# A change to a kernel

A Trainium2 kernel in raw Bass. Each change is traced through the code before it is run; then its result is given, and at the end why.

## The inputs

From the reference program:

~~~python
kernel_name = 'mk_flamingo_gated_d1_seqx_r4_56dd21'
~~~

The reference program's inputs, by name, type and shape:

~~~text
x: float32 [4, 512, 256]
ctx_768: float32 [4, 1601, 192]
g_xattn: float32 [1]
g_ffn: float32 [1]
L0_xattn_Wq: float32 [256, 256]
L0_xattn_bq: float32 [256]
L0_xattn_Wk: float32 [192, 256]
L0_xattn_bk: float32 [256]
L0_xattn_Wv: float32 [192, 256]
L0_xattn_bv: float32 [256]
L0_xattn_W1: float32 [256, 512]
L0_xattn_b1: float32 [512]
L0_xattn_W2: float32 [512, 256]
L0_xattn_b2: float32 [256]
L0_ffn_Wg_s: float32 [512, 256]
L0_ffn_Wu_s: float32 [512, 256]
L0_ffn_Wd_s: float32 [256, 512]
L0_ffn_Wg: float32 [8, 512, 256]
L0_ffn_Wu: float32 [8, 512, 256]
L0_ffn_Wd: float32 [8, 256, 512]
L0_ffn_Wr: float32 [8, 256]
L0_ffn_rb: float32 [8]
~~~

## The kernel

This version passes the check below. Parts that the changes do not touch are left out, as marked.

~~~python
from contextlib import ExitStack
import numpy as np
import concourse.bass as bass
from concourse import mybir
ALU = mybir.AluOpType
ACT = mybir.ActivationFunctionType
AX = mybir.AxisListType
F32 = mybir.dt.float32
F32R = mybir.dt.float32r
I32 = mybir.dt.int32
U32 = mybir.dt.uint32
P = 128
B, N, D = 4, 512, 256
M, C = 1601, 192
H, HD = 16, 16
F1 = 512
E = 8
DMA_RING = 4096
EPS = 1e-5
SCALE = HD ** -0.5
NT = N // P
# ... lines 22 to 28 stand in the diff
FK = F2 // P
TOP = 2
NBLK = (TOP * B * N - E) // P + E
NXB = 4
EARLY = 9
SLOTS = TOP * B * N
COMBINED = 4
# ... lines 36 to 38 left out
LAST = slice(TT - NT, TT)
# ... lines 40 to 44 left out
NR = 3
# ... lines 46 to 49 left out
ROWS = 64
VW = HD + 1
# ... lines 52 to 56 left out
    at = COMBINED * (i - (EARLY + NBLK + 3))
    return range(at, at + COMBINED) if 0 <= at < TT else range(0)
def ends():
    done = []
    for i in range(TT + NBLK + 2):
        t = tile_of(i - 2) if i >= 2 else None
        if t is not None and t in [c for j in range(i) for c in combines(j)]:
            done.append((t, "y_out", i - 1))
        done += [(t, "combined", t + 1) for t in combines(i) if t < EARLY or t + NBLK + 2 <= i]
    return done
def key_rows(mt):
    return min(P, M - mt * P)
def schedule():
# ... lines 70 to 78 left out
    def v_jobs(b):
        return [("V", b, g) for g in range(VJOBS)]
    chunks = [[] for _ in range(UNITS * MT)]
    ahead = []
    for u in range(1, UNITS):
        start = MT * (u - 1) - LEAD
        for n, chunk in enumerate(scores(u)):
# ... lines 86 to 91 left out
    for u in range(UNITS):
        b, hg = divmod(u, 4)
        at = {mt: others[MT * u + mt] for mt in range(MT)}
# ... lines 95 to 98 left out
        if hg == 0 and b > 0:
            for dt in range(2):
                at[4 + dt].append(("OT", b - 1, dt))
            for f, mt in enumerate((7, 8, 9, 11)):
                at[mt].append(("W1", b - 1, f))
            at[12].append(("W2", b - 1, 0))
        if hg == 1 and b > 0:
            at[0].append(("W2", b - 1, 1))
        if hg == 1 and b + 1 < B:
# ... lines 108 to 110 left out
        if hg == 2 and b + 1 < B:
            for mt, job in zip((0, 1, 3, 5, 6, 7, 8, 9, 11, 12), k_jobs(b + 1)[5:] + v_jobs(b + 1)):
                at[mt].append(job)
        if u == UNITS - 1:
            for n in range(B - 1):
# ... lines 116 to 121 left out
    parts = [k[6:7], k[7:8], q[1:2]] + [[("V", 0, g, i)] for g in range(VJOBS) for i in range(min(2, MT - 2 * g))]
    for n, pair in enumerate(scores(0)):
        early.append(pair)
        if n % 2 == 1 or n > 9:
            early += parts.pop(0) if parts else []
    for part in parts:
        early += part
    early += [("MX", 0)] + ahead
    b = B - 1
    last = ([("SUM", UNITS - 1), ("OT", b, 0), ("OT", b, 1)] + [("W1", b, f) for f in range(F1 // P)] +
            [("W2", b, 0), ("W2", b, 1)])
    return first, early, [(m // MT, m % MT, chunks[m], others[m]) for m in range(UNITS * MT)], last
def build(nc, I, O):
    with ExitStack() as whole:
        def kept(name, shape):
            return whole.enter_context(nc.sbuf_tensor(name, shape, F32))
        x1 = kept("x1", [P, TT, D])
        stats, mv = kept("stats", [P, TT, 6]), kept("mv", [P, TT, 2])
        veps, power, rstd = kept("veps", [P, TT]), kept("power", [P, TT]), kept("rstd", [P, TT])
        tg = kept("tg", [P, 2])
        ident = kept("ident", [P, P])
# ... lines 143 to 148 stand in the diff
        wgu_s = cold[:, 0:4 * F2].rearrange("p (k n) -> p k n", k=2)
        wd_s = cold[:, 4 * F2:4 * F2 + FK * D].rearrange("p (k n) -> p k n", k=FK)
# ... lines 151 to 157 stand in the diff
        rows = slice(k * P, (k + 1) * P)
        sp.dma_start(gu[:, k, 0:F2], I["WgT"][e, rows, :]).then_inc(done, 16)
        sp.dma_start(gu[:, k, F2:2 * F2], I["WuT"][e, rows, :]).then_inc(done, 16)
    sp.dma_start(down, I["WdT"][e].rearrange("(k p) n -> p k n", p=P)).then_inc(done, 16)
def rstd_on_pool(nc, pool, tiles, mv, veps, rstd, power, ready, at, done, before):
    n = tiles.stop - tiles.start
    pool.wait_ge(ready, at)
    nc.gpsimd.tensor_scalar(veps[:, tiles], mv[:, tiles, 1], EPS, None, ALU.add).then_inc(done, 1)
# ... lines 166 to 172 stand in the diff
                      if item[0] != "S" and (item[0] != "V" or item[3] == 0)]
    order = before + [job for _, _, _, jobs in steps for job in jobs] + last_jobs
    place = {job: n for n, job in enumerate(order)}
    pairs = [item for item in early if item[0] == "S"] + [pair for _, _, chunk, _ in steps for pair in chunk]
    pair_at = {pair: n for n, pair in enumerate(pairs)}
    ring = list(before)
    for u, mt, _, jobs in steps:
# ... lines 180 to 182 left out
    ring_at = {user: n for n, user in enumerate(ring)}
    def bank(user):
        return ring_at[user] % NR
# ... lines 186 to 188 left out
    by_act = [job for job in order if job[0] in ("XT", "V", "OT", "W1")]
    by_dve = [job for job in order if job[0] not in ("XT", "V", "OT", "W1")]
    leading = [job for job in order if job[0] in ("Q", "K")]
    freed = {job: n + 1 for jobs in (by_act, by_dve) for n, job in enumerate(jobs)}
    hi_count = {job: n + 1 for n, job in enumerate(leading)}
    def count(job):
        return place[job] + 1
    with ExitStack() as ctx:
        def sb(name, shape, dt=F32):
            return ctx.enter_context(nc.sbuf_tensor(name, shape, dt))
        def sem(name):
            return ctx.enter_context(nc.semaphore(name))
        s_ps = ctx.enter_context(nc.psum_tensor("s_ps", [P, NSP, 2, 512], F32))
        ring_ps = ctx.enter_context(nc.psum_tensor("ring_ps", [P, NR, 512], F32))
# ... lines 203 to 215 stand in the diff
        kc = parts[:, 4 * N:4 * (N + MP)].rearrange("p (t c n) -> p t c n", t=2, c=2).bitcast(F32R)
        vp = sb("vp", [P, 2, MT, H, VW])
        kst = [sb(f"kst{i}", [P, 2, MP], F32R) for i in range(NKB)]
        qst = [sb(f"qst{i}", [P, 2, N], F32R) for i in range(NKB)]
        warm = sb("warm", [P, TT])
        mpart = sb("mpart", [P, 2, 2, NT, 4])
        mx = sb("mx", [P, 4, NT])
# ... lines 223 to 225 left out
        rden = sb("rden", [P, NT, 4])
        onT = sb("onT", [P, NT, H, HD])
        onc = sb("onc", [P, 2, N])
        h1 = sb("h1", [P, F1 // P, N])
        gb2 = sb("gb2", [P, D])
        x_loaded, w_loaded = [sem(f"x_loaded{b}") for b in range(B)], sem("w_loaded")
        qk_loaded = sem("qk_loaded")
# ... lines 233 to 239 stand in the diff
        hi_ready = sem("hi_ready")
        xn_ready = sem("xn_ready")
        s_full, s_free = sem("s_full"), sem("s_free")
        job_full, free_act, free_dve = sem("job_full"), sem("free_act"), sem("free_dve")
        dve_part = sem("dve_part")
        stack_loaded = [sem(f"stack_loaded{i}") for i in range(NKB)]
        row_loaded = [sem(f"row_loaded{i}") for i in range(NKB)]
        mx_ready = sem("mx_ready")
        st_full, exp_done, pv_done, pv_free = sem("st_full"), sem("exp_done"), sem("pv_done"), sem("pv_free")
        xn2_ready = sem("xn2_ready")
        ws_loaded = sem("ws_loaded")
        stats_ready, stats2_ready = sem("stats_ready"), sem("stats2_ready")
# ... lines 252 to 258 stand in the diff
        block = ctx.enter_context(nc.Block())
        @block.sync
        def _(sp):
            def load_x(b):
# ... lines 263 to 274 stand in the diff
            for dst, r0, r1 in ((c0, 0, P), (c1, P, C)):
# ... lines 276 to 283 stand in the diff
                                 ).then_inc(half_loaded, 16)
                sp.wait_ge(free_dve, freed["Q", 0, 0])
                for c, part in ((0, 0), (1, 0), (2, 1)):
                    sp.dma_start(qst[0][c:P:4].bitcast(F32), qc[0:64, 0, part, :].bitcast(F32)
                                 ).then_inc(half_loaded, 16)
                sp.wait_ge(free_dve, freed["K", 0, 0, 3])
                for c, part in ((0, 0), (1, 1), (2, 0)):
                    sp.dma_start(kst[0][c:P:4, :, rest].bitcast(F32), kc[0:64, 0, part, rest].bitcast(F32)
                                 ).then_inc(stack_loaded[0], 16)
            def load_stacks(u):
                b, hg = divmod(u, 4)
                sp.wait_ge(free_dve, max(freed["K", b, hg // 2, 3], freed["Q", b, hg // 2]))
                if u >= NKB:
                    sp.wait_ge(st_full, 4 * MT * (u - NKB + 1))
                rows, dt = slice(64 * (hg % 2), 64 * (hg % 2) + 64), hg // 2
                for c, k_part, q_part in ((0, 0, 0), (1, 1, 0), (2, 0, 1)):
                    sp.dma_start(kst[u % NKB][c:P:4].bitcast(F32), kc[rows, dt, k_part, :].bitcast(F32)
                                 ).then_inc(stack_loaded[u % NKB], 16)
                    sp.dma_start(qst[u % NKB][c:P:4].bitcast(F32), qc[rows, dt, q_part, :].bitcast(F32)
                                 ).then_inc(stack_loaded[u % NKB], 16)
            def load_rows(u):
                sp.wait_ge(free_dve, freed["MX", u])
                sp.dma_start(qst[u % NKB][ROWS - 1:P:ROWS].rearrange("j p n -> j (p n)").bitcast(F32),
                             mneg[:].bitcast(F32)).then_inc(row_loaded[u % NKB], 16)
            sp.wait_ge(pool_ready, 3)
# ... lines 309 to 313 left out
            for b in range(2, B):
                load_x(b)
            for u in range(UNITS):
                b, hg = divmod(u, 4)
# ... lines 318 to 321 left out
                else:
                    sp.wait_ge(xn2_ready, NT * (B - 1))
                    sp.dma_start(rows_dram[0:LAST.start * P, :].rearrange("(t p) d -> p t d", p=P),
                                 xn2[:, 0:LAST.start, :]).then_inc(rows_stored, 16)
                if hg == 2 and b + 2 < B:
                    load_ctx(b + 2)
                if u == UNITS - 2:
                    sp.wait_ge(job_full, count(("V", B - 1, VJOBS - 1)))
                    load_expert(sp, I, E, wgu_s, wd_s, ws_loaded)
            sp.wait_ge(rows_stored, 16)
            sp.wait_ge(ws_loaded, 80)
        @block.gpsimd
        def _(pool):
            nc.gpsimd.memset(power[:], -0.5)
            nc.gpsimd.memset(ident[:], 0.0).then_inc(pool_ready, 1)
            pool.wait_ge(pool_ready, 1)
            nc.gpsimd.affine_select(out=ident[:], in_=ident[:], compare_op=ALU.not_equal, fill=1.0, base=0,
# ... lines 339 to 345 left out
            def make_rstd(b):
                rstd_on_pool(nc, pool, slice(b * NT, (b + 1) * NT), mv, veps, rstd, power, var_ready, first_at[b],
                             rstd_ready, 2 * b)
            def normalise(b):
                pool.wait_ge(rstd_ready, 2 * (b + 1))
                pool.wait_ge(job_full, count(("XT", b - 1, 1)))
                for t in range(NT):
                    i = b * NT + t
                    nc.gpsimd.tensor_scalar(xn[:, t, :], x1[:, i, :], mv[:, i, 0:1], rstd[:, i:i + 1],
                                            ALU.subtract, ALU.mult).then_inc(xn_ready, 1)
            def add_bias(b):
                pool.wait_ge(xn_ready, NT * (b + 1))
                pool.wait_ge(var_ready, first_at[b])
                for i in range(b * NT, (b + 1) * NT):
                    nc.gpsimd.tensor_tensor(x1[:, i, :], x1[:, i, :], gb2[:], ALU.add).then_inc(biased, 1)
            def second_norm(b):
                tiles = range(b * NT, (b + 1) * NT)
                rstd_on_pool(nc, pool, slice(b * NT, (b + 1) * NT), mv, veps, rstd, power, var_ready, second_at[b],
                             rstd_ready, 2 * (B + b))
                pool.wait_ge(rstd_ready, 2 * (B + b + 1))
                for t in tiles:
                    nc.gpsimd.tensor_scalar(xn2[:, t, :], x1[:, t, :], mv[:, t, 0:1], rstd[:, t:t + 1],
                                            ALU.subtract, ALU.mult).then_inc(xn2_ready, 1)
            make_rstd(0)
            pool.wait_ge(tanh_done, 1)
            pool.wait_ge(w_loaded, 16 * W_LOADS)
            nc.gpsimd.tensor_scalar(gb2[:], b2[:], tg[:, 0:1], None, ALU.mult).then_inc(gated, 1)
            pool.wait_ge(gated, 1)
            add_bias(0)
# ... lines 375 to 382 stand in the diff
                    add_bias(b + 2)
                if u == UNITS - 3:
                    for v in range(UNITS - NKB, UNITS):
                        pool.wait_ge(stack_loaded[v % NKB], stacks(v))
                    for done in range(B - 2):
                        second_norm(done)
                if u == UNITS - 2:
                    second_norm(B - 2)
# ... lines 391 to 404 stand in the diff
                             (b2[:], I["b2"].partition_broadcast(P)),
                             (gates[:, 0:1], I["g_xattn"].partition_broadcast(P)),
                             (gates[:, 1:2], I["g_ffn"].partition_broadcast(P)),
                             (wr[:], I["WrT"].rearrange("(k p) e -> p k e", p=P)),
                             (rb[:], I["rb"].partition_broadcast(P))):
                act.dma_start(dst, src).then_inc(w_loaded, 16)
            act.wait_ge(qk_loaded, 16 * QK_LOADS)
            nc.scalar.activation(warm[:], power[:], ACT.Identity)
            def take_pv(u):
                act.wait_ge(pv_done, MT * (u + 1))
                if u > 0:
                    act.wait_ge(job_full, count(("SUM", u - 1)))
                nc.scalar.activation(osb[:], pv_ps[:], ACT.Copy).then_inc(pv_free, 1)
            def take(job):
                kind, b = job[0], job[1]
                slot = ring_ps[:, bank(job)]
                if kind == "Q":
                    dt = job[2]
                    if dt == 0 and b > 0:
                        u = 4 * b - 1
                        act.wait_ge(stack_loaded[u % NKB], stacks(u))
                    act.wait_ge(job_full, count(job))
                    nc.scalar.activation(qc[:, dt, 0, :], slot, ACT.Identity, bias=bq[:, dt:dt + 1]
                                         ).then_inc(hi_ready, 1)
# ... lines 429 to 435 stand in the diff
                        act.wait_ge(job_full, count(("Q", b - 1, 1)))
                    act.wait_ge(job_full, count(job))
                    nc.scalar.activation(xnT[:, job[2], :], slot, ACT.Copy).then_inc(free_act, 1)
                elif kind == "V":
                    _, b, g = job
                    mts = min(2, MT - 2 * g)
                    w = key_rows(2 * g + mts - 1)
                    if b >= 2 and g == 0:
                        act.wait_ge(pv_done, 4 * MT * (b - 1))
                    act.wait_ge(job_full, count(job))
                    nc.scalar.activation(vp[0:w, b % 2, 2 * g:2 * g + mts, :, 0:HD],
                                         slot[0:w, 0:mts * D].rearrange("p (m h d) -> p m h d", h=H, d=HD), ACT.Copy
                                         ).then_inc(free_act, 1)
                elif kind == "OT":
# ... lines 450 to 456 stand in the diff
                        act.wait_ge(job_full, count(("W2", b - 1, 1)))
                    act.wait_ge(job_full, count(job))
                    nc.scalar.activation(h1[:, f, :], slot, ACT.Relu, bias=b1[:, f:f + 1]).then_inc(free_act, 1)
            for job in first:
                take(job)
            for job in before[len(first):]:
                take(job)
            act.wait_ge(w_loaded, 16 * W_LOADS)
            nc.scalar.activation(tg[:], gates[:], ACT.Tanh).then_inc(tanh_done, 1)
            def exp(idx):
# ... lines 467 to 471 left out
                nc.scalar.activation(probs[0:w, m % NPB, h, :], ring_ps[0:w, bank(("st", idx)), :], ACT.Exp,
# ... lines 473 to 489 left out
        def _(pe):
            def free_bank(user):
                if user is None:
                    return
                if user[0] == "st":
                    pe.wait_ge(exp_done, user[1] + 1)
                elif user in by_act:
# ... lines 497 to 514 stand in the diff
                slot = ring_ps[:, bank(job)]
                free_bank(bank_owner(job))
                kind = job[0]
                if kind == "XT":
                    _, b, dt = job
                    pe.wait_ge(xn_ready, NT * (b + 1))
                    for t in range(NT):
                        last = nc.tensor.transpose(slot[:, t * P:(t + 1) * P], xn[:, t, dt * P:(dt + 1) * P], ident[:])
                elif kind == "Q":
                    _, b, dt = job
                    pe.wait_ge(free_act, freed["XT", b, 1])
                    for k in range(2):
                        last = nc.tensor.matmul(slot, wq[:, k, dt * P:(dt + 1) * P], xnT[:, k, :],
                                                start=(k == 0), stop=(k == 1))
                elif kind == "K":
# ... lines 530 to 544 stand in the diff
                elif kind == "SUM":
                    pe.wait_ge(pv_free, job[1] + 2)
                    for t in range(NT):
                        last = nc.tensor.transpose(slot[:, t * P:(t + 1) * P], osb[:, t * P:(t + 1) * P], ident[:])
                elif kind == "OT":
                    _, b, dt = job
                    pe.wait_ge(free_dve, freed["SUM", 4 * b + 3])
                    heads = slice(dt * P // HD, (dt + 1) * P // HD)
                    for t in range(NT):
                        last = nc.tensor.transpose(slot[:, t * P:(t + 1) * P],
                                                   onT[:, t, heads, :].rearrange("p h d -> p (h d)"), ident[:])
                elif kind == "XT2":
                    _, b, k = job
                    pe.wait_ge(xn2_ready, NT * (b + 1))
                    for t in range(NT):
                        last = nc.tensor.transpose(slot[:, t * P:(t + 1) * P],
                                                   xn2[:, b * NT + t, k * P:(k + 1) * P], ident[:])
                elif kind == "LG":
                    b = job[1]
                    pe.wait_ge(free_dve, freed["XT2", b, 1])
                    for t in range(NT):
                        at = (b * NT + t) * P
                        for k in range(2):
                            last = nc.tensor.matmul(slot[:, t * E:(t + 1) * E], xn2T[:, k, at:at + P],
                                                    wr[:, k, :], start=(k == 0), stop=(k == 1))
                elif kind == "W1":
                    _, b, f = job
                    pe.wait_ge(free_act, freed["OT", b, 1])
                    for k in range(2):
                        last = nc.tensor.matmul(slot, w1[:, k, f * P:(f + 1) * P], onc[:, k, :],
                                                start=(k == 0), stop=(k == 1))
                elif kind == "W2":
                    _, b, half = job
                    pe.wait_ge(free_act, freed["W1", b, F1 // P - 1])
                    for i in range(2):
                        t = 2 * half + i
                        for k in range(F1 // P):
                            last = nc.tensor.matmul(slot[:, i * D:(i + 1) * D], h1[:, k, t * P:(t + 1) * P],
                                                    w2[:, k, :], start=(k == 0), stop=(k == F1 // P - 1))
                last.then_inc(job_full, 1)
            def score(pair):
# ... lines 586 to 593 left out
                for i in range(NT) if t == NT else (t,):
                    for j in range(2):
                        rows = slice(64 * j, 64 * j + ROWS - 1)
                        out = (s_ps[:, n % NSP, j, i * STAIL:(i + 1) * STAIL] if t == NT else
                               s_ps[:, n % NSP, j, 0:SFULL])
                        keys = slice(q * SFULL, MP if t == NT else (q + 1) * SFULL)
                        last = nc.tensor.matmul(out, qst[u % NKB][rows, p, i * P:(i + 1) * P],
                                                kst[u % NKB][rows, p, keys], start=True, stop=True)
                        if t < NT or i == NT - 1:
                            last.then_inc(s_full, 1)
            def st(idx):
# ... lines 605 to 610 left out
                rows = slice(64 * (h % 2), 64 * (h % 2) + ROWS)
                nc.tensor.matmul(ring_ps[0:w, bank(("st", idx)), :], kst[u % NKB][rows, h // 2, mt * P:mt * P + w],
                                 qst[u % NKB][rows, h // 2, :], start=True, stop=True).then_inc(st_full, 1)
            def pv(m):
                u, mt = divmod(m, MT)
                b, hg = divmod(u, 4)
                w = key_rows(mt)
                pe.wait_ge(exp_done, 4 * (m + 1))
                if mt == 0:
                    pe.wait_ge(free_act, freed["V", b, VJOBS - 1])
                    pe.wait_ge(pv_free, u + 1)
                values = vp[0:w, b % 2, mt].rearrange("p h o -> p (h o)")
                for h in range(4):
                    c0 = VW * (4 * hg + h)
                    c1 = min(c0 + 32, VW * H)
                    last = nc.tensor.matmul(pv_ps[32 * h:32 * h + c1 - c0, :], values[:, c0:c1],
# ... lines 627 to 633 stand in the diff
                    score(item)
                elif item[0] == "V":
                    half_value(item[2], item[3])
                else:
                    do(item)
            pe.wait_ge(free_dve, freed["MX", 0])
            pe.wait_ge(free_act, freed["V", 0, VJOBS - 1])
# ... lines 641 to 656 left out
            pv(MT * UNITS - 1)
            for job in last_jobs:
                do(job)
        @block.vector
        def _(dve):
            parts = [0]
            def own(ins):
# ... lines 664 to 672 stand in the diff
                for i in range(NT):
                    last = nc.vector.bn_stats(stats[:, i, :], x1[:, i, :])
                own(last)
                for i in range(NT):
                    last = nc.vector.bn_aggr(mv[:, i, :], stats[:, i, :])
                last.then_inc(var_ready, 1)
            def statistics(b, mt):
                if 1 <= mt <= NT:
                    dve.wait_ge(x_loaded[b], 16)
                    i = b * NT + mt - 1
                    nc.vector.bn_stats(stats[:, i, :], x1[:, i, :]).then_inc(stats_ready, 1)
                if mt == NT + 1:
                    dve.wait_ge(stats_ready, NT * b)
                    for t in range(b * NT, (b + 1) * NT):
                        last = nc.vector.bn_aggr(mv[:, t, :], stats[:, t, :])
                    last.then_inc(var_ready, 1)
            first_statistics()
            dve.wait_ge(qk_loaded, 16 * QK_LOADS)
            def normalise():
                dve.wait_ge(rstd_ready, 2)
                for t in range(NT):
                    nc.vector.tensor_scalar(xn[:, t, :], x1[:, t, :], mv[:, t, 0:1], rstd[:, t:t + 1],
                                            ALU.subtract, ALU.mult).then_inc(xn_ready, 1)
            def second_statistics(b, mt):
                i = b * NT + mt - 1
                if 1 <= mt <= NT:
                    dve.wait_ge(free_dve, freed["W2", b, 1])
                    nc.vector.bn_stats(stats[:, i, :], x1[:, i, :]).then_inc(stats2_ready, 1)
                if mt == NT + 1:
                    dve.wait_ge(stats2_ready, NT * (b + 1))
                    for t in range(b * NT, (b + 1) * NT):
                        last = nc.vector.bn_aggr(mv[:, t, :], stats[:, t, :])
                    last.then_inc(var_ready, 1)
            def top_of(pair):
# ... lines 707 to 716 left out
                if (p, t) == (1, NT):
                    dve.wait_ge(s_free, n + 1)
                    if u >= 1:
                        dve.wait_ge(job_full, count(("MX", u - 1)))
                    nc.vector.tensor_reduce(mx[:], mpart[:].rearrange("p j i t q -> p (j i) t q"), AX.X, ALU.max).then_inc(mx_ready, 1)
            def do(job):
                slot = ring_ps[:, bank(job)]
                kind = job[0]
                if kind in ("XT", "V", "OT", "W1"):
                    return
                dve.wait_ge(job_full, count(job))
                if kind == "LG":
                    at = job[1] * NT
                    nc.vector.tensor_tensor(logit[:, at:at + NT], slot[:, 0:NT * E].rearrange("p (t e) -> p t e", e=E),
                                            rb[:, None, :].to_broadcast([P, NT, E]), ALU.add
                                            ).then_inc(free_dve, 1)
                elif kind == "XT2":
                    _, b, k = job
                    nc.vector.tensor_copy(xn2T[:, k, b * N:(b + 1) * N], slot).then_inc(free_dve, 1)
                elif kind == "Q":
                    _, b, dt = job
                    dve.wait_ge(hi_ready, hi_count[job])
                    nc.vector.scalar_tensor_tensor(out=qc[:, dt, 1, :], in0=slot, scalar=bq[:, dt:dt + 1],
                                                   in1=qc[:, dt, 0, :].bitcast(F32), op0=ALU.add, op1=ALU.subtract
# ... lines 741 to 749 stand in the diff
                    u = job[1]
                    if u >= 1:
                        dve.wait_ge(row_loaded[(u - 1) % NKB], ROW_LOADS * ((u - 1) // NKB + 1))
                    nc.vector.tensor_scalar(mneg[:], slot[0:16, 0:P], -1.0, None, ALU.mult).then_inc(free_dve, 1)
                elif kind == "SUM":
                    u = job[1]
                    b, hg = divmod(u, 4)
                    if hg == 0 and b > 0:
                        dve.wait_ge(job_full, count(("OT", b - 1, 1)))
                    sums = slot.rearrange("p (t h j) -> p t h j", t=NT, h=4)
                    own(nc.vector.reciprocal(rden[:], sums[:, :, :, HD]))
                    nc.vector.tensor_tensor(onT[:, :, 4 * hg:4 * hg + 4, :], sums[:, :, :, 0:HD],
                                            rden[:, :, :, None].to_broadcast([P, NT, 4, HD]), ALU.mult
                                            ).then_inc(free_dve, 1)
                elif kind == "W2":
                    _, b, half = job
                    dve.wait_ge(biased, NT * (b + 1))
                    at = b * NT + 2 * half
                    nc.vector.scalar_tensor_tensor(out=x1[:, at:at + 2, :].rearrange("p t d -> p (t d)"), in0=slot,
                                                   scalar=tg[:, 0:1],
                                                   in1=x1[:, at:at + 2, :].rearrange("p t d -> p (t d)"),
                                                   op0=ALU.mult, op1=ALU.add).then_inc(free_dve, 1)
            normalise()
            for item in first + early:
                if item[0] == "S":
                    top_of(item)
                elif item[0] != "V":
                    do(item)
            for u, mt, chunk, jobs in steps:
                b, hg = divmod(u, 4)
# ... lines 780 to 785 left out
                if hg == 0 and b + 1 < B:
                    statistics(b + 1, mt)
                if hg == 3 and b > 0:
# ... lines 789 to 791 left out
def experts(nc, I, O, x1, stats, mv, veps, power, rstd, tg, ident, rows_dram, picked_dram, shared):
    xn2, xn2T, wgu_s, wd_s, wr, rb, logit = shared
    with ExitStack() as ctx:
        def sb(name, shape, dt=F32):
            return ctx.enter_context(nc.sbuf_tensor(name, shape, dt))
        def sem(name):
            return ctx.enter_context(nc.semaphore(name))
# ... lines 799 to 803 left out
        wd = sb("wd", [P, E, FK, D])
# ... lines 805 to 826 left out
        xb, xbT = sb("xb", [P, NXB, D]), sb("xbT", [P, 2, 2, P])
        ysb = sb("ysb", [P, NXB, D])
# ... lines 829 to 840 left out
        picked = wgu[:, 0:B].rearrange("p b k n -> p b (k n)").rearrange("p b (c t d) -> p b c t d", c=2, d=D)
# ... lines 842 to 858 left out
        picked_loaded = [sem(f"picked_loaded{b}") for b in range(B)]
# ... lines 860 to 863 left out
        def _(sp):
            for e in range(E):
                load_expert(sp, I, e, wgu[:, e], wd[:, e], w_e[e])
            for i in range(NXB):
                sp.wait_ge(y_stored[i], 16 * ((NBLK - 1 - i) // NXB + 1))
            for b in range(B):
                for c in range(2):
                    at = c * B * N + b * N
                    sp.dma_start(picked[:, b, c], picked_dram[at:at + N, :].rearrange("(t p) d -> p t d", p=P)
                                 ).then_inc(picked_loaded[b], 16)
            for t, last, count in ends():
                sp.wait_ge(y_out if last == "y_out" else combined, count)
                sp.dma_start(O["out"][t // NT, (t % NT) * P:(t % NT + 1) * P, :], x1[:, t, :]).then_inc(out_done, 16)
            sp.wait_ge(out_done, 16 * TT)
        @block.gpsimd
        def _(pool):
# ... lines 880 to 886 left out
            nc.gpsimd.iota(id_i[:], pattern=[[B * N, 2], [P, TT]], base=1, channel_multiplier=1).then_inc(consts, 1)
            nc.gpsimd.iota(trash_i[:], pattern=[[P, NBLK]], base=SLOTS + 1, channel_multiplier=1).then_inc(consts, 1)
            rstd_on_pool(nc, pool, LAST, mv, veps, rstd, power, ln, 1, sq, 0)
            def gather(r):
                if r >= NXB:
                    pool.wait_ge(t_full, r - NXB + 1)
                pool.indirect_dma_start(xb[:, r % NXB, :], None, rows_dram[:],
# ... lines 894 to 907 left out
        def _(act):
# ... lines 909 to 913 left out
            def take_ht(i):
# ... lines 915 to 917 left out
                nc.scalar.activation(hT[:, i % 2].rearrange("p k n -> p (k n)"), ht_ps[:, i % 2, :],
                                     ACT.Copy).then_inc(ht_copied, 1)
            for i in range(JOBS + 1):
                if i < JOBS:
                    silu(i)
                if i == 0:
                    act.wait_ge(xn2_ready, NT)
                    act.dma_start(rows_dram[LAST.start * P:LAST.stop * P, :].rearrange("(t p) d -> p t d", p=P),
# ... lines 926 to 932 left out
        def _(pe):
            owners = {}
            def turn_last():
                pe.wait_ge(xn2_ready, NT)
                for k, bank in enumerate((t_ps, y_ps)):
                    for t in range(NT):
                        last = nc.tensor.transpose(bank[:, t * P:(t + 1) * P],
                                                   xn2[:, LAST.start + t, k * P:(k + 1) * P], ident[:])
# ... lines 941 to 965 left out
            def turn_block(r):
# ... lines 967 to 969 left out
                for k in range(2):
                    last = nc.tensor.transpose(t_ps[:, k * P:(k + 1) * P], xb[:, r % NXB, k * P:(k + 1) * P], ident[:])
# ... lines 972 to 994 left out
            def turn_hidden(i):
# ... lines 996 to 998 left out
                for k in range(FK):
                    last = nc.tensor.transpose(ht_ps[:, i % 2, k * P:(k + 1) * P], h_sb[:, i % 2, k * P:(k + 1) * P],
                                               ident[:])
                last.then_inc(ht_full, 1)
            def down(i):
# ... lines 1004 to 1007 left out
                for k in range(FK):
                    w = wd_s[:, k, :] if tile_of(i) is not None else wd[:, bass.ds(owners[r], 1), k, :]
                    last = nc.tensor.matmul(y_ps[:, 0:D], hT[:, i % 2, k, :], w, start=(k == 0), stop=(k == FK - 1))
# ... lines 1011 to 1029 left out
        def _(dve):
# ... lines 1031 to 1036 left out
            for t in last_tiles:
                last = nc.vector.bn_stats(stats[:, t, :], x1[:, t, :])
            own(last)
            for t in last_tiles:
                last = nc.vector.bn_aggr(mv[:, t, :], stats[:, t, :])
            last.then_inc(ln, 1)
            dve.wait_ge(sq, 2)
            for t in last_tiles:
                nc.vector.tensor_scalar(xn2[:, t, :], x1[:, t, :], mv[:, t, 0:1], rstd[:, t:t + 1],
                                        ALU.subtract, ALU.mult).then_inc(xn2_ready, 1)
# ... lines 1047 to 1051 left out
            nc.vector.tensor_scalar(rows_f[:], count_f[:], float(P), None, ALU.mult)
            nc.vector.tensor_scalar(thr[:], count_f[:, 0:TT], float(P), None, ALU.mult)
            nc.vector.tensor_scalar(tri[:], tri_i[:], 0.0, None, ALU.is_gt)
            def take_last():
                dve.wait_ge(turned, 1)
                for k, bank in enumerate((t_ps, y_ps)):
                    nc.vector.tensor_copy(xn2T[:, k, LAST.start * P:LAST.stop * P], bank[:]).then_inc(xn2T_ready, 1)
# ... lines 1059 to 1078 left out
            def make_slots():
# ... lines 1080 to 1092 left out
                own(nc.vector.tensor_tensor(below[:], tri[:], nblk[:, None, :].to_broadcast([P, E, E]), ALU.mult))
                own(nc.vector.tensor_reduce(base[:], below[:], AX.X, ALU.add))
                own(nc.vector.tensor_scalar(base[:], base[:], float(P), None, ALU.mult))
# ... lines 1096 to 1098 left out
                for c in range(2):
                    own(nc.vector.tensor_tensor(pick[:], hot[:, c], pos[:], ALU.mult))
# ... lines 1101 to 1104 left out
                own(nc.vector.tensor_tensor(first_row[:], slot_f[:], lane[:], ALU.subtract))
            def make_hot(g):
# ... lines 1107 to 1109 left out
                tiles = slice(t, t + HOT)
# ... lines 1111 to 1114 left out
                nc.vector.tensor_tensor(hot_blk[:, c, tiles], in_blk[:],
                                        ids[:, c, tiles, None].to_broadcast([P, HOT, NCOL]), ALU.mult
                                        ).then_inc(hot_ready, 1)
            def make_lists():
                dve.wait_ge(held_full, 1)
                own(nc.vector.tensor_copy(held[:], t_ps[:, 3 * TT * E:3 * TT * E + NBLK]))
                own(nc.vector.tensor_scalar(second[:], held[:], float(B * N), float(-B * N), ALU.is_gt, ALU.mult))
# ... lines 1122 to 1128 left out
                own(nc.vector.scalar_tensor_tensor(out=pad[:], in0=held[:], scalar=0.0, in1=trash[:],
                                                   op0=ALU.is_equal, op1=ALU.mult))
# ... lines 1131 to 1133 left out
                own(nc.vector.tensor_scalar(gated[:], top[:, :, 0:2], tg[:, 1:2], None, ALU.mult))
            def hidden(i):
# ... lines 1136 to 1138 left out
                nc.vector.tensor_tensor(h_sb[:, i % 2, :], s_sb[:, i % 2, :], gu_ps[:, i % 2, 1, :],
                                        ALU.mult).then_inc(h_ready, 1)
# ... lines 1141 to 1145 left out
            def take_y(i):
                dve.wait_ge(y_full, i + 1)
                r, t = i - EARLY, tile_of(i)
                if t is not None:
                    if t >= EARLY and i + 2 > EARLY + NBLK + 3 + t // COMBINED:
                        dve.wait_ge(combined, t + 1)
                    nc.vector.scalar_tensor_tensor(out=x1[:, t, :], in0=y_ps[:, 0:D], scalar=tg[:, 1:2],
                                                   in1=x1[:, t, :], op0=ALU.mult, op1=ALU.add).then_inc(y_out, 1)
# ... lines 1154 to 1156 left out
                nc.vector.tensor_copy(ysb[:, r % NXB, :], y_ps[:, 0:D]).then_inc(y_out, 1)
            def combine(i):
                for c in range(2):
                    for t in combines(i):
# ... lines 1161 to 1165 left out
                        nc.vector.scalar_tensor_tensor(out=x1[:, t, :], in0=picked[:, t // NT, c, t % NT, :],
                                                       scalar=gated[:, t, c:c + 1], in1=x1[:, t, :], op0=ALU.mult,
# ... lines 1168 to 1189 left out
def turn(a, how):
    if how == "stacks":
        return by_stacks(a)
    if how == "stack columns":
        return by_stacks(a).reshape(-1, P).T
    if how == "columns":
        return a.reshape(-1, P).T
    return np.transpose(a, how) if how else a
_INS = {
# ... lines 1199 to 1205 stand in the diff
    "WgT": (("L0_ffn_Wg", "L0_ffn_Wg_s"), (0, 2, 1)), "WuT": (("L0_ffn_Wu", "L0_ffn_Wu_s"), (0, 2, 1)),
    "WdT": (("L0_ffn_Wd", "L0_ffn_Wd_s"), (0, 2, 1)),
    "WrT": ("L0_ffn_Wr", (1, 0)), "rb": ("L0_ffn_rb", None),
}
def kernel(**inputs):
    import concourse.bacc as bacc
    from concourse.bass_utils import run_bass_kernel_spmd
# ... lines 1213 to 1223 left out
    out = nc.dram_tensor("out_0", (B, N, D), F32, kind="ExternalOutput").ap()
# ... lines 1225 to 1227 left out
~~~

## The check

Each version is built for the chip and then run in the instruction-level simulator with its race detector on. The run must end, and the outputs must be finite and agree with the reference within bounds. A version can fail by a data race, a semaphore race, a deadlock, NaN or inf, wrong values, a read of memory that it has not written, or a refusal by the build. The simulator fills memory that was never written with NaN and refuses most reads of bytes that still belong to an earlier tile. The race detector takes semaphore waits and drains, with what follows from them, as order. Queue order serves between TensorE's matmuls and transposes, except in the row-tile case below; on another engine it does not order a compute instruction's write after an earlier compute instruction's read, whatever the distance. It also counts as data races, when nothing orders them, two engines on one PSUM bank and 32-partition quadrant, reads included; two matmuls from different row tiles of one tiling mode into one bank and quadrant; and two Pool instructions in which different Q7 cores both read or both write the same 16 partitions, the cores being counted from each operand's start partition. A wait on an engine's compute instruction covers its earlier compute instructions. Most reads of SBUF or PSUM bytes last written under another tensor's name are refused, padding included.

## Change 1, to the kernel above

~~~diff
--- before.py
+++ after.py
@@ -22,7 +22,7 @@
 TT = B * NT
 MT = (M + P - 1) // P
 MP = 1604
-KCH = MP // 4
+KCUT = (0, 402, 804, 1204, MP)
 VJOBS = (MT + 1) // 2
 UNITS = B * H // 4
 F2 = 512
@@ -143,6 +143,8 @@
         rows_dram = nc.dram_tensor("rows", (B * N, D), F32).ap()
         picked_dram = nc.dram_tensor("picked", (SLOTS + NBLK * P, D), F32).ap()
         parts = kept("parts", [P, 4 * (N + MP)])
+        with nc.sbuf_tensor("c0_lo", [P, MP], F32R) as c0_lo:
+            pass
         cold = kept("cold", [P, 2 * MP])
         xn2 = parts[:, 0:TT * D].rearrange("p (t d) -> p t d", d=D)
         xn2T = parts[:, TT * D:2 * TT * D].rearrange("p (k n) -> p k n", k=2)
@@ -151,7 +153,7 @@
         wr, rb = kept("wr", [P, 2, E]), kept("rb", [P, E])
         logit = kept("logit", [P, TT, E])
         shared = (xn2, xn2T, wgu_s, wd_s, wr, rb, logit)
-        attention(nc, I, x1, stats, mv, veps, power, rstd, tg, ident, rows_dram, parts, cold, shared)
+        attention(nc, I, x1, stats, mv, veps, power, rstd, tg, ident, rows_dram, parts, cold, c0_lo, shared)
         experts(nc, I, O, x1, stats, mv, veps, power, rstd, tg, ident, rows_dram, picked_dram, shared)
 def load_expert(sp, I, e, gu, down, done):
     for k in range(2):
@@ -166,7 +168,7 @@
     pool.wait_ge(done, before + 1)
     nc.gpsimd.tensor_tensor(rstd[:, tiles], veps[:, tiles], power[:, 0:n], ALU.pow).then_inc(done, 1)
 def attention(nc, I, x1, stats, mv, veps, power, rstd, tg, ident, rows_dram,
-              parts, cold, shared):
+              parts, cold, c0_lo, shared):
     xn2, xn2T, wgu_s, wd_s, wr, rb, logit = shared
     first, early, steps, last_jobs = schedule()
     before = first + [item[0:3] if item[0] == "V" else item for item in early
@@ -203,13 +205,19 @@
         pv_ps = ctx.enter_context(nc.psum_tensor("pv_ps", [P, 512], F32))
         gates = sb("gates", [P, 2])
         wq = sb("wq", [P, 2, D])
-        wk0, wk1 = sb("wk0", [P, D]), sb("wk1", [P, D])
-        wv0, wv1 = sb("wv0", [P, D]), sb("wv1", [P, D])
+        with nc.sbuf_tensor("w_rest", [P, 4 * D], F32R) as w_rest:
+            wk0_lo, wv0_lo, wk1_lo, wv1_lo = (w_rest[:, i * D:(i + 1) * D] for i in range(4))
+        w_kv = sb("w_kv", [P, 4 * D])
+        wk0, wv0, wk1, wv1 = (w_kv[:, i * D:(i + 1) * D] for i in range(4))
         bq, bk, b1 = sb("bq", [P, 2]), sb("bk", [P, 2]), sb("b1", [P, F1 // P])
         b2 = sb("b2", [P, D])
         w1 = sb("w1", [P, 2, F1])
         w2 = sb("w2", [P, F1 // P, D])
         c0, c1 = cold[:, 0:MP], cold[:, MP:2 * MP]
+        c0_hi, c1_both = sb("c0_hi", [P, MP], F32R), sb("c1_both", [P, MP], F32R)
+        wk0_hi, wv0_hi = sb("wk0_hi", [P, D], F32R), sb("wv0_hi", [P, D], F32R)
+        wk1_twice, wv1_twice = sb("wk1_twice", [P, D], F32R), sb("wv1_twice", [P, D], F32R)
+        bv = sb("bv", [P, 2])
         xn = sb("xn", [P, NT, D])
         xnT = sb("xnT", [P, 2, N])
         qc = parts[:, 0:4 * N].rearrange("p (t c n) -> p t c n", t=2, c=2).bitcast(F32R)
@@ -233,7 +241,8 @@
         ctx_loaded = sem("ctx_loaded")
         ctx_begun = sem("ctx_begun")
         half_loaded = sem("half_loaded")
-        padded = sem("padded")
+        ctx_hi, ctx_lo = sem("ctx_hi"), sem("ctx_lo")
+        w_hi, w_lo = sem("w_hi"), sem("w_lo")
         pool_ready = sem("pool_ready")
         var_ready, rstd_ready = sem("var_ready"), sem("rstd_ready")
         tanh_done = sem("tanh_done")
@@ -252,7 +261,7 @@
         biased = sem("biased")
         gated = sem("gated")
         rows_stored = sem("rows_stored")
-        QK_LOADS, W_LOADS = 5, 11
+        QK_LOADS, W_LOADS = 6, 12
         STACK_LOADS, ROW_LOADS = 16 * 6, 16
         def stacks(u):
             return STACK_LOADS * (u // NKB + 1) - (STACK_LOADS // 2 if u % NKB == 0 else 0)
@@ -263,12 +272,11 @@
                 sp.dma_start(x1[:, b * NT:(b + 1) * NT, :],
                              I["x"][b].rearrange("(t p) d -> p t d", p=P)).then_inc(x_loaded[b], 16)
             def load_ctx(b):
-                if b > 0:
-                    sp.wait_ge(job_full, count(("V", b - 1, VJOBS - 1)))
-                for dst, r0, r1 in ((c0, 0, P), (c1, P, C)):
-                    sp.dma_start(dst[0:r1 - r0, 0:M], I["ctxT"][b, r0:r1, :]).then_inc(ctx_loaded, 16)
-                    sp.dma_start(dst[0:r1 - r0, M:MP], I["ctxT"][b, r0:r1, 2 * M - MP:M]).then_inc(ctx_loaded, 16)
-            cut = 2 * KCH
+                sp.wait_ge(job_full, count(("V", b - 1, VJOBS - 1)))
+                for dst, r0, r1 in ((c0, 0, P), (c1[0:C - P], P, C), (c1[C - P:P], P, C)):
+                    sp.dma_start(dst[:, 0:M], I["ctxT"][b, r0:r1, :]).then_inc(ctx_loaded, 16)
+                    sp.dma_start(dst[:, M:MP], I["ctxT"][b, r0:r1, 2 * M - MP:M]).then_inc(ctx_loaded, 16)
+            cut = KCUT[2]
             sp.dma_start(c0[:, 0:cut], I["ctxT"][0, 0:P, 0:cut]).then_inc(ctx_begun, 16)
             sp.dma_start(c1[0:C - P, 0:cut], I["ctxT"][0, P:C, 0:cut]).then_inc(ctx_begun, 16)
             load_x(0)
@@ -276,8 +284,8 @@
                 sp.dma_start(dst[0:r1 - r0, cut:M], I["ctxT"][0, r0:r1, cut:M]).then_inc(ctx_loaded, 16)
                 sp.dma_start(dst[0:r1 - r0, M:MP], I["ctxT"][0, r0:r1, 2 * M - MP:M]).then_inc(ctx_loaded, 16)
             def load_first_stacks():
-                half = slice(0, 2 * KCH)
-                rest = slice(2 * KCH, MP)
+                half = slice(0, KCUT[2])
+                rest = slice(KCUT[2], MP)
                 sp.wait_ge(free_dve, freed["K", 0, 0, 1])
                 for c, part in ((0, 0), (1, 1), (2, 0)):
                     sp.dma_start(kst[0][c:P:4, :, half].bitcast(F32), kc[0:64, 0, part, half].bitcast(F32)
@@ -375,8 +383,32 @@
             make_rstd(1)
             normalise(1)
             add_bias(1)
+            def round_to(hi, raw, done):
+                nc.gpsimd.tensor_scalar(hi, raw, 1.0, None, ALU.mult).then_inc(done, 1)
+            def rest_of(lo, raw, hi, done):
+                nc.gpsimd.tensor_tensor(lo, raw, hi.bitcast(F32), ALU.subtract).then_inc(done, 1)
+            pool.wait_ge(job_full, count(("V", 0, VJOBS - 1)))
+            for raw, hi in ((wk0, wk0_hi), (wv0, wv0_hi), (wk1, wk1_twice), (wv1, wv1_twice)):
+                round_to(hi[:], raw, w_hi)
+            pool.wait_ge(w_hi, 4)
+            for raw, hi, lo, rows in ((wk0, wk0_hi, wk0_lo, P), (wv0, wv0_hi, wv0_lo, P),
+                                      (wk1, wk1_twice, wk1_lo, C - P), (wv1, wv1_twice, wv1_lo, C - P)):
+                rest_of(lo[0:rows], raw[0:rows], hi[0:rows, :], w_lo)
+            def part_ctx(b, q):
+                cols = slice(KCUT[q], KCUT[q + 1])
+                pool.wait_ge(ctx_loaded, 64 + 96 * b)
+                round_to(c0_hi[:, cols], c0[:, cols], ctx_hi)
+                round_to(c1_both[:, cols], c1[:, cols], ctx_hi)
+                pool.wait_ge(ctx_hi, 8 * (b - 1) + 2 * (q + 1))
+                rest_of(c0_lo[:, cols], c0[:, cols], c0_hi[:, cols], ctx_lo)
+                pool.wait_ge(ctx_lo, 8 * (b - 1) + 2 * q + 1)
+                rest_of(c1_both[C - P:P, cols], c1[C - P:P, cols], c1_both[C - P:P, cols], ctx_lo)
+                pool.wait_ge(ctx_lo, 8 * (b - 1) + 2 * (q + 1))
             for u in range(UNITS):
                 b, hg = divmod(u, 4)
+                if hg == 1 and b + 1 < B:
+                    for q in range(4):
+                        part_ctx(b + 1, q)
                 if hg == 3 and b + 2 < B:
                     make_rstd(b + 2)
                     normalise(b + 2)
@@ -391,14 +423,13 @@
         @block.scalar
         def _(act):
             for dst, src in ((wk0[:], I["Wk"][0:P, :]), (wk1[0:C - P, :], I["Wk"][P:C, :]),
-                             (bk[:], I["bk"]),
+                             (wk1[C - P:P, :], I["Wk"][P:C, :]), (bk[:], I["bk"]),
                              (wq[:], I["Wq"].rearrange("(k p) n -> p k n", p=P)),
                              (bq[:], I["bq"])):
                 act.dma_start(dst, src).then_inc(qk_loaded, 16)
             act.wait_ge(pool_ready, 1)
-            act.wait_ge(padded, 2)
             for dst, src in ((wv0[:], I["Wv"][0:P, :]), (wv1[0:C - P, :], I["Wv"][P:C, :]),
-                             (wv1[C - P:C - P + 1, :], I["bv"].partition_broadcast(1)),
+                             (wv1[C - P:P, :], I["Wv"][P:C, :]), (bv[:], I["bv"]),
                              (w1[:], I["W1"].rearrange("(k p) n -> p k n", p=P)),
                              (w2[:], I["W2"].rearrange("(k p) n -> p k n", p=P)),
                              (b1[:], I["b1"]),
@@ -429,7 +460,7 @@
                 elif kind == "K":
                     _, b, dt, q = job
                     act.wait_ge(job_full, count(job))
-                    nc.scalar.activation(kc[:, dt, 0, q * KCH:(q + 1) * KCH], slot[:, 0:KCH], ACT.Identity,
+                    nc.scalar.activation(kc[:, dt, 0, KCUT[q]:KCUT[q + 1]], slot[:, 0:KCUT[q + 1] - KCUT[q]], ACT.Identity,
                                          bias=bk[:, dt:dt + 1]).then_inc(hi_ready, 1)
                 elif kind == "XT":
                     if b > 0:
@@ -450,7 +481,8 @@
                     if b > 0:
                         act.wait_ge(job_full, count(("W1", b - 1, F1 // P - 1)))
                     act.wait_ge(job_full, count(job))
-                    nc.scalar.activation(onc[:, job[2], :], slot, ACT.Copy).then_inc(free_act, 1)
+                    nc.scalar.activation(onc[:, job[2], :], slot, ACT.Identity, bias=bv[:, job[2]:job[2] + 1]
+                                         ).then_inc(free_act, 1)
                 elif kind == "W1":
                     f = job[2]
                     if b > 0:
@@ -497,18 +529,21 @@
                     pe.wait_ge(free_act, freed[user])
                 else:
                     pe.wait_ge(free_dve, freed[user])
-            def value_tile(slot, mt):
+            def value_tile(slot, b, mt):
                 w, i = key_rows(mt), mt % 2
-                for k, (c, wv) in enumerate(((c0, wv0), (c1, wv1))):
+                products = (((c0, wv0), (c1[0:C - P], wv1[0:C - P])) if b == 0 else
+                            ((c0_hi, wv0_hi), (c0_hi, wv0_lo), (c0_lo, wv0_hi),
+                             (c1_both, wv1_twice), (c1_both[0:C - P], wv1_lo[0:C - P])))
+                for k, (c, wv) in enumerate(products):
                     last = nc.tensor.matmul(slot[0:w, i * D:(i + 1) * D], c[:, mt * P:mt * P + w], wv[:, :],
-                                            start=(k == 0), stop=(k == 1))
+                                            start=(k == 0), stop=(k == len(products) - 1))
                 return last
             def half_value(g, i):
                 if i == 0:
                     free_bank(bank_owner(("V", 0, g)))
                 if (g, i) == (0, 0):
                     pe.wait_ge(w_loaded, 16 * W_LOADS)
-                last = value_tile(ring_ps[:, bank(("V", 0, g))], 2 * g + i)
+                last = value_tile(ring_ps[:, bank(("V", 0, g))], 0, 2 * g + i)
                 if i == 1 or 2 * g + 1 == MT:
                     last.then_inc(job_full, 1)
             def do(job):
@@ -530,15 +565,22 @@
                     _, b, dt, q = job
                     if b == 0:
                         pe.wait_ge(ctx_begun, 32)
-                    if b > 0 or q >= 2:
-                        pe.wait_ge(ctx_loaded, 64 * (b + 1))
-                    for k, (w, c) in enumerate(((wk0, c0), (wk1, c1))):
-                        last = nc.tensor.matmul(slot[:, 0:KCH], w[:, dt * P:(dt + 1) * P],
-                                                c[:, q * KCH:(q + 1) * KCH], start=(k == 0), stop=(k == 1))
+                        if q >= 2:
+                            pe.wait_ge(ctx_loaded, 64)
+                        products = ((wk0, c0), (wk1[0:C - P], c1[0:C - P]))
+                    else:
+                        pe.wait_ge(w_lo, 4)
+                        pe.wait_ge(ctx_lo, 8 * (b - 1) + 2 * (q + 1))
+                        products = ((wk0_hi, c0_hi), (wk0_lo, c0_hi), (wk0_hi, c0_lo),
+                                    (wk1_twice, c1_both), (wk1_lo[0:C - P], c1_both[0:C - P]))
+                    for k, (w, c) in enumerate(products):
+                        last = nc.tensor.matmul(slot[:, 0:KCUT[q + 1] - KCUT[q]], w[:, dt * P:(dt + 1) * P],
+                                                c[:, KCUT[q]:KCUT[q + 1]], start=(k == 0),
+                                                stop=(k == len(products) - 1))
                 elif kind == "V":
                     _, b, g = job
                     for mt in range(2 * g, min(2 * g + 2, MT)):
-                        last = value_tile(slot, mt)
+                        last = value_tile(slot, b, mt)
                 elif kind == "MX":
                     pe.wait_ge(mx_ready, job[1] + 1)
                     last = nc.tensor.transpose(slot[0:16, 0:P], mx[:].rearrange("p h t -> p (h t)"), ident[:])
@@ -627,7 +669,6 @@
                                             probs[0:w, m % NPB, h, :], start=(mt == 0), stop=(mt == MT - 1))
                 last.then_inc(pv_done, 1)
             pe.wait_ge(pool_ready, 2)
-            pe.wait_ge(padded, 3)
             pe.wait_ge(qk_loaded, 16 * QK_LOADS)
             for item in first + early:
                 if item[0] == "S":
@@ -664,9 +705,6 @@
                 parts[0] += 1
                 ins.then_inc(dve_part, 1)
                 dve.wait_ge(dve_part, parts[0])
-            nc.vector.memset(wk1[64:P, :], 0.0).then_inc(padded, 1)
-            nc.vector.memset(wv1[64:P, :], 0.0).then_inc(padded, 1)
-            nc.vector.memset(c1[64:P, :], 1.0).then_inc(padded, 1)
             nc.vector.memset(pv_ps[:], 0.0).then_inc(pv_free, 1)
             def first_statistics():
                 dve.wait_ge(x_loaded[0], 16)
@@ -741,9 +779,10 @@
                                                    ).then_inc(free_dve, 1)
                 elif kind == "K":
                     _, b, dt, q = job
-                    cols = slice(q * KCH, (q + 1) * KCH)
+                    cols = slice(KCUT[q], KCUT[q + 1])
                     dve.wait_ge(hi_ready, hi_count[job])
-                    nc.vector.scalar_tensor_tensor(out=kc[:, dt, 1, cols], in0=slot[:, 0:KCH], scalar=bk[:, dt:dt + 1],
+                    nc.vector.scalar_tensor_tensor(out=kc[:, dt, 1, cols], in0=slot[:, 0:KCUT[q + 1] - KCUT[q]],
+                                                   scalar=bk[:, dt:dt + 1],
                                                    in1=kc[:, dt, 0, cols].bitcast(F32), op0=ALU.add, op1=ALU.subtract
                                                    ).then_inc(free_dve, 1)
                 elif kind == "MX":
@@ -1199,7 +1238,7 @@
     "x": ("x", None), "g_xattn": ("g_xattn", None), "g_ffn": ("g_ffn", None),
     "Wq": ("L0_xattn_Wq", "stacks"), "bq": ("L0_xattn_bq", "stack columns"),
     "Wk": ("L0_xattn_Wk", "stacks"), "bk": ("L0_xattn_bk", "stack columns"),
-    "Wv": ("L0_xattn_Wv", None), "bv": ("L0_xattn_bv", None),
+    "Wv": ("L0_xattn_Wv", None), "bv": ("L0_xattn_bv", "columns"),
     "W1": ("L0_xattn_W1", None), "b1": ("L0_xattn_b1", "columns"),
     "W2": ("L0_xattn_W2", None), "b2": ("L0_xattn_b2", None),
     "ctxT": ("ctx_768", (0, 2, 1)),
~~~

### Trace

**Step 1. The hunks in order.**
- `KCH` becomes `KCUT = (0, 402, 804, 1204, MP)`: chunk widths 402, 402, 400, 400.
- `c0_lo` [P, MP] F32R is opened and closed at once, just before `cold`.
- `attention` receives `c0_lo` (call and signature).
- `w_rest` [P, 4D] F32R is opened and closed, giving four `_lo` views. `w_kv` follows and holds `wk0, wv0, wk1, wv1`.
- New tensors: `c0_hi`, `c1_both`, `wk0_hi`, `wv0_hi`, `wk1_twice`, `wv1_twice`, `bv`.
- `padded` is replaced by `ctx_hi`, `ctx_lo`, `w_hi`, `w_lo`.
- `QK_LOADS, W_LOADS = 6, 12`.
- `load_ctx` issues six DMAs and fills `c1[64:128]` with a second copy.
- `half` and `rest` are cut at 804.
- Pool gains `round_to`, `rest_of` and `part_ctx`.
- ScalarE loads duplicate `wk1` and `wv1` rows, and `bv`. The `padded` wait goes.
- K evacuation uses `KCUT`. OT evacuation adds `bv`.
- `value_tile` and the K job use two products for b = 0 and five otherwise.
- The PE `padded` wait and three DVE memsets go.
- `bv` is laid out as "columns".

**Step 2. Which bytes do the closed tensors hold?** `with nc.sbuf_tensor("c0_lo", ...) as c0_lo: pass` frees its range, and `cold = kept("cold", [P, 2 * MP])` is the next allocation. `c0_lo` is 6416 bytes per partition, the size of `c0 = cold[:, 0:MP]`. `w_rest` and `w_kv` are both 4096 bytes with the same view order, so `wk0_lo` matches `wk0`. The construction makes each `_lo` an F32R alias written in place over its raw tensor. Both cases, shared and separate bytes, are tested below.

**Step 3. Do reads see the right name?**
- `rest_of(c0_lo[:, cols], c0[:, cols], ...)` reads under `cold` the bytes that the `load_ctx` DMA last wrote under `cold`, then writes them as `c0_lo`.
- The four chunks are disjoint and cover 0..1604, so chunk q + 1 still carries the name `cold` when read.
- PE for b > 0 reads `c0_lo`, never `c0`. The next `load_ctx` rewrites every column of `c0` before Pool reads it again.
- `wk1_lo[0:64]` and `wv1_lo[0:64]` are written on 64 rows and read as `[0:C - P]`. The raw weights are not read after `rest_of`.
- `load_expert(sp, I, E, wgu_s, wd_s, ...)` writes 4·512 + 4·256 = 3072 columns under `cold` before their reads.

No read of a foreign name appears in either case.

**Step 4. Load counts.** The `qk_loaded` list is wk0, wk1 low, wk1 high, bk, wq, bq: six. The `w_loaded` list is wv0, wv1 twice, bv, w1, w2, b1, b2, two gates, wr, rb: twelve. For `ctx_loaded`, batch 0 gives four DMAs, 64. Each `load_ctx` gives 96, so `64 + 96 * b` is 160, 256, 352, each a full total. `load_ctx(b)` issues behind job V(b−1), which follows PE's own waits on the earlier batch, so two batches never share a count. The call `load_ctx(1)` is in lines left out.

**Step 5. Removed memsets.** For b = 0 the products are `wk1[0:C - P]`, `c1[0:C - P]`, `wv1[0:C - P]`, rows that the DMAs fill. `c1[64:128]` is first read by `round_to(c1_both[:, cols], c1[:, cols])` for b = 1, after 160. The old ones-row carried `bv`. Softmax weights sum to one, so adding `bv` to `onc` is equivalent. `Wv` is not reordered, so feature `dt * 128 + p` matches "columns". `bv` is read at OT behind `act.wait_ge(w_loaded, ...)`. The dropped waits guarded only the memsets.

**Step 6. Weight split on Pool.** The wait `job_full >= count(("V", 0, VJOBS - 1))` must cover PE's reads of raw `wk`. In `parts`, `k[6:7], k[7:8]` precede all V parts, so V(0, 6) is later, and a wait covers earlier PE instructions. Pool already waited `w_loaded` at 192. The `qk_loaded` total reaches it through PE. `pool.wait_ge(w_hi, 4)` separates rounding from subtraction. The `_lo` writes touch disjoint columns, all operands start at partition 0, and PE waits `w_lo >= 4`.

**Step 7. `part_ctx` counts.** For b = 1, q = 0: `ctx_hi` reaches 2 and the wait is 2. `ctx_lo` waits are 1, then 2. For b = 2, q = 1: 8 + 4 = 12, then 11 and 12. For b = 3, q = 3: 24, then 23 and 24. PE's wait `8 * (b - 1) + 2 * (q + 1)` equals the last of these. Each value is met by one increment of one engine.

**Step 8. Q7 cores and partitions.** `rest_of(c1_both[C - P:P, cols], ...)` starts at partition 64, so core 0 is counted on partitions 64..79, which core 4 touched in the full-width instructions. Before it stand `ctx_hi` (both rounds done) and `ctx_lo` at `2q + 1`, which covers every earlier Pool instruction. After it stands the final `ctx_lo` wait. Both sides are fenced. The 64-row weight instructions start at 0 and keep the same cores.

**Step 9. Overwriting `c0_hi`, `c1_both`, `c0_lo` for the next batch.** PE reads them in K(b) and V(b). `part_ctx(b + 1)` waits `ctx_loaded`, whose DMAs issued after `job_full >= count(("V", b, VJOBS - 1))`. In the `hg == 2` list K jobs precede `v_jobs`, and ten slots hold 3 + 7 jobs. The same chain orders the DMA write of `c0` after PE's reads of `c0_lo`, and after Pool's reads through `ctx_lo` of q = 3, which K(b, 1, 3) waits for before any V(b) job.

**Step 10. Can Pool block PE?** `part_ctx(2)` at u = 5 needs `load_ctx(2)`, issued at u = 2 after V(1, 6), a job of unit 2. Before it Pool runs `normalise(2)`, waiting on XT(1, 1), long done. `part_ctx(3)` at u = 9 precedes `second_norm` at u = 13. `part_ctx(1)` at u = 1 needs batch-0 work, `load_ctx(1)` and, through `make_rstd(1)` ahead of it on Pool, DVE's batch-1 statistics of unit 0. No cycle shows in the printed lines.

**Step 11. Values and banks.** `c1_both` holds hi on rows 0..63 and lo on 64..127. With `wk1_twice` this gives hi·hi + hi·lo, and `wk1_lo[0:64]` adds lo·hi. Within one group of K or V products the 64-row matmuls start at partition 0, row tile 0, beside 128-row matmuls of another tiling mode, so the row-tile rule is not met there. Widths stay at or under 402 of 512 columns.

**Step 12. Legality and space.** New here are Pool writes to F32R and F32R matmuls for K, of width 402 and 400, and for V. The widths are even and the starts element-aligned. On further F32R rules the Trainium skill does not say. SBUF grows by 2·6416 + 4·1024 + `bv`, about 16.6 KiB per partition when the aliases share bytes. The total cannot be formed, since `NKB`, `probs` and others are left out.

**Step 13. Forecast.** No printed line yields a certain fault. The remaining risks are, in order, a build refusal for space or an F32R operand, then a race in unseen ordering. The riskiest new access is the partition-64 in-place `rest_of(c1_both[C - P:P, cols], ...)`, closed by `pool.wait_ge(ctx_lo, 8 * (b - 1) + 2 * q + 1)` before it and `pool.wait_ge(ctx_lo, 8 * (b - 1) + 2 * (q + 1))` after it. The version is expected to pass.

Verdict before the run: it passes the check (chance of passing: 62 in 100).

### Result

The version passed the check. It also gave the right result on a Trainium2 chip.

## Why change 1 passed

A near version failed with a data race:

~~~text
RaceCondition: Serialization hazard (Pool instruction with Q7 core 4 reading SBUF partitions 64-79 then Pool instruction with Q7 core 0 reading SBUF partitions 64-79): the earlier instruction is Pool instruction #43 and engine Pool is only synchronized with Pool instructions through #42 when the current instruction issues; two Q7 cores both reading, or both writing, the same 16 SBUF partitions at the same time can corrupt data and hang the Pool engine (seen on trn2 hardware). Make the Pool engine wait for the earlier instruction's completion before it issues the current one.
Earlier instruction:
[cut]
~~~

From that version to this one:

~~~diff
--- before.py
+++ after.py
@@ -402,5 +402,7 @@
                 pool.wait_ge(ctx_hi, 8 * (b - 1) + 2 * (q + 1))
                 rest_of(c0_lo[:, cols], c0[:, cols], c0_hi[:, cols], ctx_lo)
+                pool.wait_ge(ctx_lo, 8 * (b - 1) + 2 * q + 1)
                 rest_of(c1_both[C - P:P, cols], c1[C - P:P, cols], c1_both[C - P:P, cols], ctx_lo)
+                pool.wait_ge(ctx_lo, 8 * (b - 1) + 2 * (q + 1))
             for u in range(UNITS):
                 b, hg = divmod(u, 4)
~~~

The weakest place is `rest_of(c1_both[C - P:P, cols], ...)` in `part_ctx`. Its operands start at partition 64, while its Pool neighbours start at 0.

The deciding rule comes from the check and the message. Cores are counted from each operand's start partition, and two different cores may not both read, or both write, the same 16 partitions unordered.

In the near version the last wait was on `ctx_hi`, covering the two `round_to` instructions, which fits "through #42". Instruction #43 is then likely the full-width `rest_of(c0_lo[:, cols], ...)`, with core 4 on partitions 64-79. The current instruction is likely the partition-64 subtraction, with core 0 there. The two share no tensor bytes.

`pool.wait_ge(ctx_lo, 8 * (b - 1) + 2 * q + 1)` closes that pair: for b = 1, q = 0 it waits for 1, the increment of the `c0_lo` subtraction. The wait at `2 * (q + 1)` separates the partition-64 subtraction from the next full-width Pool instruction. Removing only that wait is not run.

The message puts core 0 on 64-79 and forbids a read-read pair. The near version on a chip is not run.

The trace in hindsight. Step 8 decided it: it counted core 0 on partitions 64..79 against core 4 and named both `ctx_lo` waits, the lines the near version lacks.

One number is off. Step 12 says "about 16.6 KiB", but 2·6416 + 4·1024 + 8 = 16936 bytes, 16.5 KiB.

The result settles the doubts on SBUF space and on F32R Pool writes and matmuls, in the build and on the chip.

Step 2 inferred the aliasing from allocation order. Step 4 rested on the left-out call `load_ctx(1)`, steps 6 and 9 on the left-out K job list, and step 10's "long done" on the left-out placement of the XT jobs.

To carry over. When a change adds a Pool instruction whose operands start at another partition than its Pool neighbours' operands, count the Q7 cores from each start partition. Check for a completion wait both before and after it, even where the neighbours share no bytes with it.
